# A change to a kernel

A Trainium2 kernel in Tile. Each change is traced through the code before it is run; then its result is given, and at the end why.

## The inputs

From the reference program:

~~~python
kernel_name = 'mk_pixart_resid_d1_seqx_r4_7ef65d'
~~~

The reference program's inputs, by name, type and shape:

~~~text
x: float32 [16, 128, 256]
ctx_1024: float32 [16, 128, 256]
cond_1024: float32 [16, 256]
L0_xcond_ln1_w: float32 [256]
L0_xcond_ln1_b: float32 [256]
L0_xcond_ln2_w: float32 [256]
L0_xcond_ln2_b: float32 [256]
L0_xcond_Wq: float32 [1024, 256]
L0_xcond_Wkv: float32 [2048, 256]
L0_xcond_Wo: float32 [256, 1024]
L0_ffn_router_DE: float32 [256, 8]
L0_ffn_w1_eDF: float32 [8, 256, 704]
L0_ffn_w3_eDF: float32 [8, 256, 704]
L0_ffn_w2_eFD: float32 [8, 704, 256]
L0_ffn_ws1_DF: float32 [256, 704]
L0_ffn_ws3_DF: float32 [256, 704]
L0_ffn_ws2_FD: float32 [704, 256]
~~~

## The kernel

This version passes the check below. Parts that the changes do not touch are left out, as marked.

~~~python
from contextlib import ExitStack
import concourse.bass as bass
import concourse.tile as tile
from concourse import mybir
from concourse.bass import ds, ts
from concourse.masks import make_identity
from concourse._compat import with_exitstack
F32 = mybir.dt.float32
I32 = mybir.dt.int32
AF = mybir.ActivationFunctionType
ALU = mybir.AluOpType
AX = mybir.AxisListType
PSUM = bass.MemoryType.PSUM
Offset = bass.IndirectOffsetOnAxis
P = 128
# ... lines 16 to 37 left out
):
    nc = tc.nc
    B, S, D = x.shape
    INNER = wq_t.shape[1]
    E, F = w1.shape[0], w1.shape[2]
    HD = 64
    H = INNER // HD
    NP = H // 2
    DC = D // P
    NG = B // 2
    FC = F // P
    FR = F - FC * P
# ... lines 50 to 52 left out
    TB = 2 * P
    BL = 32
    NB = P // BL
    NF = FC + 1
# ... lines 57 to 63 left out
    const = ctx.enter_context(tc.tile_pool(name="const", bufs=1))
    keep = ctx.enter_context(tc.tile_pool(name="keep", bufs=1, side="right"))
    mwork = ctx.enter_context(tc.tile_pool(name="mwork", bufs=2, side="right"))
    ps_s = ctx.enter_context(tc.tile_pool(name="ps_s", bufs=2, space=PSUM))
    ps_m = ctx.enter_context(tc.tile_pool(name="ps_m", bufs=3, space=PSUM))
    ps_o = ctx.enter_context(tc.tile_pool(name="ps_o", bufs=1, space=PSUM))
# ... lines 70 to 80 left out
    idle = mwork.tile([P, FC + 1, TB], F32, tag="mid", name="idle")
    nc.vector.memset(idle[:, 0, :], 0.0)
    idle_ps = ps_m.tile([P, TB], F32, tag="mm", name="idle_ps")
# ... lines 84 to 89 left out
    zero = mwork.tile([P, TB], F32, tag="sl", name="zero")
# ... lines 91 to 93 left out
    x_rows = tc.dram_tile([NT, D], F32, name="x_rows")
    h_rows = tc.dram_tile([NT + 1, D], F32, name="h_rows")
    s_rows = tc.dram_tile([NT + 1, D], F32, name="s_rows")
    hT = keep.tile([P, DC, NT], F32, name="hT")
    scores = const.tile([P, B, E], F32, name="scores")
    def newton(pool, v, n, tag):
        half = pool.tile([P, n], F32, tag=tag + "h", name=tag + "h")
        nc.vector.tensor_scalar(half, v, -0.5, None, ALU.mult)
        seed = pool.tile([P, n], I32, tag=tag + "s", name=tag + "s")
        nc.vector.tensor_scalar(seed, v.bitcast(I32), 1, None, ALU.logical_shift_right)
        yi = pool.tile([P, n], I32, tag=tag + "i", name=tag + "i")
        nc.vector.tensor_scalar(yi, seed, -1.0, RSQRT_SEED, ALU.mult, ALU.add)
        y = yi.bitcast(F32)
        for k in range(3):
            a = pool.tile([P, n], F32, tag=tag + "a", name=tag + "a")
            nc.vector.tensor_tensor(a, y, y, ALU.mult)
            nc.vector.tensor_tensor(a, a, half, ALU.mult)
            y1 = pool.tile([P, n], F32, tag=f"{tag}y{k}", name=f"{tag}y{k}")
# ... lines 112 to 119 stand in the diff
        w13 = shared["w13"] = w13.rearrange("p (c f) -> p c f", c=DC)
        a1 = ws1.rearrange("(c p) f -> p c f", p=P)
        a3 = ws3.rearrange("(c p) f -> p c f", p=P)
        nc.gpsimd.dma_start(out=w13[:, :, 0:F], in_=a1)
        nc.gpsimd.dma_start(out=w13[:, :, F : F + FR], in_=a3[:, :, FC * P : F])
        nc.gpsimd.dma_start(out=w13[:, :, F + FR : 2 * F], in_=a3[:, :, 0 : FC * P])
    def load_shared_down():
        wd = shared["wd"] = keep.tile([P, FC + 1, D], F32, name="wsd")
        nc.gpsimd.dma_start(
            out=wd[:, 0:FC, :], in_=ws2[0 : FC * P, :].rearrange("(c p) d -> p c d", p=P)
        )
        nc.gpsimd.memset(wd[0 : P - FR, FC, :], 0.0)
        nc.gpsimd.dma_start(out=wd[P - FR : P, FC, :], in_=ws2[FC * P : F, :])
    def product(t, ps, col):
        for c in range(DC):
            nc.tensor.matmul(
                ps,
                lhsT=shared["w13"][:, c, ds(col, P)],
                rhs=hT[:, c, ts(t, TB)],
# ... lines 139 to 141 left out
    def hidden(t, mid, f):
        sl = mwork.tile([P, TB], F32, tag="sl", name=f"sl_{t}_{f}")
        if f < FC:
            ps = ps_m.tile([P, 2, TB], F32, tag="mm", name=f"p_{t}_{f}")
# ... lines 146 to 148 left out
            nc.vector.tensor_tensor(mid[:, f, :], ps[:, 1, :], sl, ALU.mult)
            return
        ps = ps_m.tile([P, TB], F32, tag="mm", name=f"pr_{t}")
        product(t, ps, FC * P)
        nc.scalar.activation(sl[P - FR : P, :], ps[0:FR, :], AF.Silu)
        nc.vector.tensor_tensor(
            mid[P - FR : P, FC, :], ps[P - FR : P, :], sl[P - FR : P, :], ALU.mult
        )
    def down(t, mid, xr):
        rows = slice(t * TB, (t + 1) * TB)
        py = ps_m.tile([P, 2, D], F32, tag="mm", name=f"ys_{t}")
        for i in range(2):
            for f in range(FC + 1):
                nc.tensor.matmul(
                    py[:, i, :],
                    lhsT=mid[:, f, ts(i, P)],
                    rhs=shared["wd"][:, f, :],
                    start=(f == 0),
                    stop=(f == FC),
                )
        nc.vector.tensor_tensor(xr, py, xr, ALU.add)
        nc.gpsimd.dma_start(out=s_rows[rows, :].rearrange("(b p) d -> p b d", p=P), in_=xr)
    def shared_expert():
        pend = None
        for t in range(NT // TB - 1):
            rows = slice(t * TB, (t + 1) * TB)
            xr = mwork.tile([P, 2, D], F32, tag="xr", name=f"xr_{t}", bufs=3)
            nc.gpsimd.dma_start(out=xr, in_=x_rows[rows, :].rearrange("(b p) d -> p b d", p=P))
            mid = mwork.tile([P, FC + 1, TB], F32, tag="mid", name=f"mid_{t}")
            nc.gpsimd.memset(mid[0 : P - FR, FC, :], 0.0)
            for f in range(FC + 1):
                hidden(t, mid, f)
                yield
            if pend is not None:
                down(*pend)
                yield
            pend = (t, mid, xr)
        yield "last"
# ... lines 187 to 189 left out
    def held(mid):
        t = NT // TB - 1
        xr = mwork.tile([P, 2, D], F32, tag="xr", name=f"xr_{t}", bufs=3)
        nc.gpsimd.memset(mid[0 : P - FR, FC, :], 0.0)
        for f in range(FC + 1):
            hidden(t, mid, f)
            yield
        for i in range(2):
            load = nc.sync.dma_start(out=xr[:, i, :], in_=out[B - 2 + i])
            for s in scattered:
                tc.add_manual_dep(
# ... lines 201 to 203 left out
                    reason="rows of any token may come from any tile",
                )
        for i in range(2):
            py = ps_m.tile([P, D], F32, tag="mm", name=f"ys_{t}_{i}")
            for f in range(FC + 1):
                nc.tensor.matmul(
                    py,
                    lhsT=mid[:, f, ts(i, P)],
                    rhs=shared["wd"][:, f, :],
                    start=(f == 0),
                    stop=(f == FC),
                )
            nc.vector.tensor_tensor(xr[:, i, :], py, xr[:, i, :], ALU.add)
            nc.sync.dma_start(out=out[B - 2 + i], in_=xr[:, i, :])
    def shared_unit():
        return next(stream, None)
    with ExitStack() as at:
        wts = at.enter_context(tc.tile_pool(name="wts", bufs=1))
        work = at.enter_context(tc.tile_pool(name="work", bufs=2))
        small = at.enter_context(tc.tile_pool(name="small", bufs=3))
        xres, tokens = {}, {}
        early = keep.tile([P, DC * 2 * F], F32, tag="late", name="early")
        ctx_rows = early[:, DC * INNER : DC * INNER + 2 * D].rearrange("p (i d) -> p i d", i=2)
        def load_tokens(g):
            b0 = 2 * g
            xres[g] = work.tile([P, 2, D], F32, tag="xres", name=f"xres_{g}", bufs=4)
            nc.sync.dma_start(out=xres[g], in_=x[b0 : b0 + 2].rearrange("b p d -> p b d"))
            tokens[g] = ctx_rows
            nc.sync.dma_start(
                out=tokens[g], in_=lat_ctx[b0 : b0 + 2].rearrange("b p d -> p b d")
            )
        xres[0] = work.tile([P, 2, D], F32, tag="xres", name="xres_0", bufs=4)
# ... lines 236 to 239 left out
        k_sums = wts.tile([P, 3, 2, 256], F32, name="k_sums")
        v_sums = wts.tile([P, 3, 2, 256], F32, name="v_sums")
        wo = wts.tile([P, NP, D], F32, name="wo")
        nc.sync.dma_start(out=xres[0][:, 0, :], in_=x[0])
# ... lines 244 to 254 left out
        nc.sync.dma_start(out=xres[0][:, 1, :], in_=x[1])
# ... lines 256 to 279 left out
        def inputs(g):
            st = {}
            def stats(i):
                if i == 0:
                    st["mv"] = small.tile([P, 4, 2], F32, tag="inmv", name=f"inmv_{g}")
                for k in (2 * i, 2 * i + 1):
                    t = (xres[g] if i == 0 else tokens[g])[:, k % 2, :]
                    s6 = small.tile([P, 6], F32, tag="inst", name=f"inst_{g}_{k}")
                    nc.vector.bn_stats(s6, t)
                    nc.vector.bn_aggr(st["mv"][:, k, :], s6)
            def variances():
                mv = st["mv"]
# ... lines 292 to 296 left out
                st["newton"] = newton(small, v, 4, "j4")
            def iterate(n):
                for _ in range(n):
                    st["r"] = next(st["newton"])
            def scale(i):
                if i == 0:
                    st["z"] = work.tile([P, 2, D], F32, tag="z", name=f"z_{g}", bufs=1)
                for k in (2 * i, 2 * i + 1):
                    t = (xres[g] if i == 0 else tokens[g])[:, k % 2, :]
                    o = (st["z"] if i == 0 else tokens[g])[:, k % 2, :]
                    normed(o, t, (st["mv"][:, k, 0:1], st["r"][:, k : k + 1]))
            def transpose(chunks):
                cs, z = tokens[g], st["z"]
                if chunks[0] == 0:
                    kvTs[g] = work.tile([P, 2 * DC, 2, 2, S], F32, tag="kvT", name=f"kvT_{g}")
                kvT = kvTs[g]
                for c in chunks:
                    pt = ps_m.tile([P, 2, 2, S], F32, tag="mm", name=f"kvt_{g}_{c}")
# ... lines 315 to 335 left out
            return (
                [lambda: stats(0), lambda: stats(1), variances]
                + [lambda: iterate(1)] * 3
                + [lambda: scale(0), lambda: scale(1)],
                transpose,
            )
        def first_inputs(i):
            if i == 0:
                kvTs[0] = work.tile([P, 2 * DC, 2, 2, S], F32, tag="kvT", name="kvT_0")
            pair = (tokens[0][:, i, :], xres[0][:, i, :])
# ... lines 346 to 370 left out
            z = work.tile([P, 2, D], F32, tag="z", name=f"fz_{i}", bufs=1)
            for c in range(DC):
                for k, t in enumerate(pair):
                    normed(z[:, k, ts(c, P)], t[:, ts(c, P)], (mv[:, k, 0:1], r[:, k : k + 1]))
            for c in range(DC):
                pt = [
                    ps_m.tile([P, S], F32, tag="mm", name=f"fkvt_{i}_{c}_0"),
# ... lines 378 to 389 left out
                nc.scalar.activation(
                    kvTs[0][:, c, i, 1, :],
                    pt[1],
                    AF.Identity,
                    bias=mod_b[:, c, i : i + 1],
                    scale=mod_w[:, c, i : i + 1],
                )
        QK = 1.0 / (HD ** 0.5)
        HS = H // 2
# ... lines 399 to 404 left out
        def q_half(g, h):
            qTs[g, h] = half(work, g, h, [P, HC, 2, S], "qT")
# ... lines 407 to 420 left out
        def q_keep(g, j):
            at = 2 * (j % 2)
            nc.scalar.activation(
                qTs[g, j // 2][:, at : at + 2], pqs.pop((g, j)), AF.Copy, scale=QK
            )
        def q_unit(g, j):
            for jj in range(2):
                q_piece(g, j, jj, ps_m, "mm")
# ... lines 429 to 434 left out
        def k_plain(b, h, m):
            g, i = b // 2, b % 2
            if (g, h) not in kTs:
                kTs[g, h] = half(work, g, h, [P, 2, HC, 2 * S], "kT")
            pk = ps_m.tile([P, 2, 2 * S], F32, tag="mm", name=f"pk_{b}_{h}_{m}")
# ... lines 440 to 446 left out
                        stop=(c == DC - 1),
                    )
            nc.scalar.copy(*keys_in_blocks(kTs[g, h][:, i, 2 * m : 2 * m + 2, :], pk))
        def v_plain(b, h, t):
            g, i = b // 2, b % 2
            if (g, h) not in vs:
                vs[g, h] = half(work, g, h, [P, 2, 2, INNER // 2], "v")
            pv = ps_m.tile([P, 512], F32, tag="mm", name=f"pv_{b}_{h}_{t}")
            for c in range(DC):
                nc.tensor.matmul(
                    pv,
                    lhsT=kvTs[g][:, c, i, t, :],
                    rhs=wv[:, c, ts(h, 512)],
                    start=(c == 0),
# ... lines 461 to 475 stand in the diff
            engine.tensor_tensor(blk(2, 1), blk(1, 1), blk(0, 1), ALU.subtract)
            engine.tensor_tensor(blk(2, 0), blk(0, 1), blk(0, 0), ALU.subtract)
            engine.tensor_tensor(blk(3, 0), blk(1, 1), blk(2, 0), ALU.subtract)
            engine.tensor_tensor(blk(3, 1), blk(3, 0), blk(1, 0), ALU.subtract)
        def k_block(h, m, c):
            return wks[2 * h + m][:, c, :]
        def v_block(h, m, c):
            return wv[:, c, ds(h * 512 + m * 256, 256)]
        class Seven:
            def __init__(self, kind, g, h):
                self.kind, self.g, self.h = kind, g, h
                if kind == "k":
                    self.o = kTs[g, h] = half(work, g, h, [P, 2, HC, 2 * S], "kT")
                else:
                    self.o = vs[g, h] = half(work, g, h, [P, 2, 2, INNER // 2], "v")
                self.bank = {}
                block, sums = (k_block, k_sums) if kind == "k" else (v_block, v_sums)
                T = kvTs[g]
                self.pair = {
                    1: (block(h, 0, 0), T[:, 0, 0]),
                    2: (block(h, 0, 1), T[:, 1, 0]),
                    3: (sums[:, 2, h, :], T[:, 1, 1]),
                    4: (block(h, 1, 1), T[:, 3, 1]),
                    5: (sums[:, 0, h, :], T[:, 2, 0]),
                    6: (sums[:, 1, h, :], T[:, 3, 0]),
                    7: (block(h, 1, 0), T[:, 2, 1]),
                }
            def product(self, n, bank, first=True):
                if first and bank not in self.bank:
                    self.bank[bank] = ps_m.tile(
                        [P, 2, 256], F32, tag="mm", name=f"s{self.kind}{bank}_{self.g}_{self.h}"
# ... lines 507 to 531 left out
            def join(self, m, i, bank, op=ALU.add):
                o, b = self.views(m, i, bank)
                if op is ALU.add:
# ... lines 535 to 540 left out
        p_blocks = [
            [
                tc.dram_tile([NB, BL, NB, 2 * (HS // 2) * BL], F32, name=f"p_blocks_{k}_{n}")
# ... lines 544 to 548 left out
        pes, sums, pTs, heads_out, outT = {}, {}, {}, {}, {}
        def logits(u):
            g, i, h = of_step(u)
            pes[u] = work.tile([P, HS, 2 * S], F32, tag="pe", name=f"pe_{u}")
            sums[u] = small.tile([P, HS], F32, tag="sums", name=f"sums_{u}")
            ps = []
            for n in range(2):
                pl = ps_s.tile([P, 2, 2, 2 * S], F32, tag="S", name=f"S_{u}_{n}")
                for j in range(2):
                    k = 2 * n + j
                    for r in range(2):
                        rows = slice(r * HD, (r + 1) * HD)
                        nc.tensor.matmul(
                            pl[:, r, j, :],
                            lhsT=qTs[g, h][rows, k, i, :],
                            rhs=kTs[g, h][rows, i, k, :],
# ... lines 565 to 571 left out
            nc.vector.tensor_reduce(nmx, pl, AX.X, ALU.max, negate=True)
            return nmx
        def exponents(u, n, pl, nmx, which=range(4)):
            for x in which:
                j, r = x // 2, x % 2
                h = 4 * n + x
                nc.scalar.activation(
                    pes[u][:, h, :],
                    pl[:, r, j, :],
                    AF.Exp,
                    bias=nmx[:, r, j : j + 1],
                    accum_out=sums[u][:, h : h + 1],
                )
        def normalise(u, n):
            rs = small.tile([P, 4], F32, tag="rs", name=f"rs_{u}_{n}")
# ... lines 587 to 593 stand in the diff
                nc.vector.transpose(
                    px[:, :, t].rearrange("p j h q -> p h j q"),
                    pes[u][:, ts(n, 4), ts(t, S)].rearrange("p h (j k) -> p h j k", k=BL),
                )
            nc.sync.dma_start(
                out=p_blocks[u % 2][n].rearrange("i k j x -> (i k) (j x)"),
                in_=px.rearrange("p j t h q -> p (j t h q)"),
            )
        def fetch(u):
            pTs[u] = work.tile([P, 2, NB, 2, HS // 2, BL], F32, tag="pT", name=f"pT_{u}")
            for n in range(2):
                nc.sync.dma_start(
                    out=pTs[u][:, n].rearrange("p i t h q -> p i (t h q)"),
                    in_=p_blocks[u % 2][n].rearrange("i k j x -> (k j) i x"),
                )
        def weigh(u):
            g, i, h = of_step(u)
            o = ps_o.tile([P, HC, S], F32, tag="O", name=f"O_{u}")
# ... lines 612 to 622 left out
        def keep_heads(u):
            outT[u] = work.tile([P, HC, S], F32, tag="oT", name=f"oT_{u}", bufs=3)
            nc.scalar.copy(outT[u], heads_out.pop(u))
        def finish_piece(b, n, pool, tag):
            if n == 0:
                pws[b] = pool.tile([P, D], F32, tag=tag, name=f"pw_{b}")
# ... lines 629 to 633 left out
        def finish_add(b):
            xr = xres[b // 2][:, b % 2, :]
            nc.vector.tensor_tensor(xr, pws.pop(b), xr, ALU.add)
        def finish(b):
            for n in range(4):
                finish_piece(b, n, ps_m, "mm")
            finish_add(b)
        def moe_inputs(g):
            b0 = 2 * g
            st = {}
            def stats():
                xr = st["x"] = xres[g]
                rows = slice(b0 * S, (b0 + 2) * S)
                nc.sync.dma_start(
                    out=s_rows[rows, :].rearrange("(b p) d -> p b d", p=P), in_=xr
                )
                mv = small.tile([P, 2, 2], F32, tag="hmv", name=f"hmv_{g}")
                for i in range(2):
                    s6 = small.tile([P, 6], F32, tag="hst", name=f"hst_{g}_{i}")
                    nc.vector.bn_stats(s6, xr[:, i, :])
                    nc.vector.bn_aggr(mv[:, i, :], s6)
                st["mv"] = mv
            def variances():
                v = small.tile([P, 2], F32, tag="hv", name=f"hv_{g}")
                nc.vector.tensor_scalar(v, st["mv"][:, :, 1], EPS, None, ALU.add)
                st["newton"] = newton(small, v, 2, "j2")
            def iterate():
                st["r"] = next(st["newton"])
            def scale():
                st["h"] = work.tile([P, 2, D], F32, tag="z", name=f"h_{g}", bufs=1)
                for i in range(2):
                    normed(st["h"][:, i, :], st["x"][:, i, :], (st["mv"][:, i, 0:1], st["r"][:, i : i + 1]))
                rows = slice(b0 * S, (b0 + 2) * S)
                nc.sync.dma_start(
                    out=h_rows[rows, :].rearrange("(b p) d -> p b d", p=P), in_=st["h"]
                )
                xres.pop(g)
            def transpose():
                h = st["h"]
                ph = ps_m.tile([P, DC, 2, S], F32, tag="mm", name=f"ph_{g}")
# ... lines 674 to 678 left out
            def choose(pool=ps_m, tag="mm"):
# ... lines 680 to 690 left out
            return [stats, variances] + [iterate] * 3 + [scale], transpose, choose
        t_blocks = [
            [tc.dram_tile([4, NB, BL, NB, BL], F32, name=f"t_blocks_{k}_{c}") for c in range(DC)]
            for k in range(2)
        ]
        h_blocks = [
            [tc.dram_tile([2, NB, BL, NB, BL], F32, name=f"h_blocks_{k}_{c}") for c in range(DC)]
            for k in range(2)
        ]
        def norms(gt, gh):
            st = {}
            nt, nh = (4 if gt is not None else 0), (2 if gh is not None else 0)
            def var():
                if "v" not in st:
                    st["v"] = small.tile([P, nt + nh], F32, tag=f"jv{nt + nh}", name=f"jv_{gt}_{gh}")
                return st["v"]
            def t_stats(i):
                if i == 0:
                    st["tmv"] = small.tile([P, 4, 2], F32, tag="inmv", name=f"inmv_{gt}")
                for k in (2 * i, 2 * i + 1):
                    t = (xres[gt] if i == 0 else tokens[gt])[:, k % 2, :]
                    s6 = small.tile([P, 6], F32, tag="inst", name=f"inst_{gt}_{k}")
                    nc.vector.bn_stats(s6, t)
                    nc.vector.bn_aggr(st["tmv"][:, k, :], s6)
            def t_variances():
                v, mv = var(), st["tmv"]
# ... lines 717 to 720 left out
            def h_stats():
                rows = slice(2 * gh * S, (2 * gh + 2) * S)
                xr = xres[gh]
                nc.sync.dma_start(
                    out=x_rows[rows, :].rearrange("(b p) d -> p b d", p=P), in_=xr
                )
                mv = st["hmv"] = small.tile([P, 2, 2], F32, tag="hmv", name=f"hmv_{gh}")
                for i in range(2):
                    s6 = small.tile([P, 6], F32, tag="hst", name=f"hst_{gh}_{i}")
                    nc.vector.bn_stats(s6, xr[:, i, :])
                    nc.vector.bn_aggr(mv[:, i, :], s6)
            def h_variances():
                nc.vector.tensor_scalar(
                    var()[:, nt : nt + 2], st["hmv"][:, :, 1], EPS, None, ALU.add
                )
            def iterate():
                for st["r"] in newton(small, var(), nt + nh, f"j{nt + nh}"):
                    pass
            def t_scale(i):
                if i == 0:
                    st["z"] = work.tile([P, 2, D], F32, tag="z", name=f"z_{gt}", bufs=1)
# ... lines 742 to 760 stand in the diff
                        in_=px[:, c].rearrange("p m j q -> p m (j q)"),
                    )
            def t_fetch():
                kvTs[gt] = work.tile([P, 2 * DC, 2, 2, S], F32, tag="kvT", name=f"kvT_{gt}")
                for c in range(DC):
                    nc.sync.dma_start(
                        out=kvTs[gt][:, c].rearrange("p b t (i q) -> p (b t i) q", q=BL),
                        in_=t_blocks[gt % 2][c].rearrange("m i k j q -> (k j) (m i) q"),
# ... lines 769 to 785 stand in the diff
            def h_turn():
                rows = mwork.tile([P, 2, D], F32, tag="xr", name=f"hx_{gh}", bufs=3)
                px = rows.rearrange("p i d -> p (i d)").rearrange(
                    "p (c m j q) -> p c m j q", c=DC, m=2, j=NB
                )
                for m in range(2):
                    nc.vector.transpose(
                        px[:, :, m],
                        st["h"][:, m, :].rearrange("p (c k j) -> p c j k", c=DC, k=BL),
                    )
                for c in range(DC):
                    nc.sync.dma_start(
                        out=h_blocks[gh % 2][c].rearrange("m i k j q -> (i k) m (j q)"),
                        in_=px[:, c].rearrange("p m j q -> p m (j q)"),
                    )
            def h_fetch():
                cols = ds(2 * gh * S, 2 * S)
                for c in range(DC):
                    nc.sync.dma_start(
                        out=hT[:, c, cols].rearrange("p (m q) -> p m q", q=BL),
                        in_=h_blocks[gh % 2][c].rearrange("m i k j q -> (k j) (m i) q"),
                    )
            return dict(
                t_stats=t_stats, t_variances=t_variances, h_stats=h_stats, h_variances=h_variances,
                iterate=iterate, t_scale=t_scale, t_turn=t_turn, t_fetch=t_fetch, modulate=modulate,
                h_scale=h_scale, h_turn=h_turn, h_fetch=h_fetch,
# ... lines 812 to 814 left out
        def plain_step(u, units, side=(), behind=()):
# ... lines 816 to 829 left out
            normalise(u, 0)
            exponents(u, 1, ps[1], nm)
            unit()
            normalise(u, 1)
            unit()
            for f in side:
                f()
            while len(units) > 1:
                unit()
            turn(u, 0)
            turn(u, 1)
            fetch(u)
            for f in behind:
                f()
# ... lines 844 to 850 stand in the diff
                    f()
            def other(n):
                if n < len(between):
                    between[n]()
                if n in kept:
                    kept[n]()
            ps = logits(u)
# ... lines 858 to 863 stand in the diff
            other(0)
            seven.product(1, "X")
            seven.hold(0, 0, "X")
            exponents(u, 0, ps[0], nm[0], (2, 3))
            aside(0)
            seven.product(5, "Z")
            other(1)
            normalise(u, 0)
            seven.hold(1, 1, "Z")
            seven.product(6, "X", False)
            seven.hold(0, 1, "X")
            exponents(u, 1, ps[1], nm[1])
            aside(1)
            seven.product(2, "Y")
            seven.join(0, 0, "Y")
# ... lines 879 to 891 stand in the diff
            fetch(u)
            aside(3)
            for f in behind:
                f()
            weigh(u - 1)
        def finishing(b):
            return [lambda n=n: finish_piece(b, n, ps_o, "O") for n in range(4)], {3: lambda: finish_add(b)}
        def asking(g, h):
            j = 2 * h
            return (
                [lambda n=n: q_piece(g, j + n // 2, n % 2, ps_o, "O") for n in range(4)],
                {1: lambda: q_keep(g, j), 3: lambda: q_keep(g, j + 1)},
            )
        modulation()
        first_inputs(0)
# ... lines 907 to 916 stand in the diff
            f()
        for j in range(4):
            q_unit(0, j)
        def second_inputs(c):
            transpose([c])
            if c == DC - 1:
                load_tokens(2)
        pairs, choices = {}, {}
        for g in range(NG):
            b0, b1 = 2 * g, 2 * g + 1
            u = 4 * g
            gt, gh = (g + 2 if g + 2 < NG else None), (g - 1 if g else None)
            now = pairs[g] = norms(gt, gh)
# ... lines 930 to 1001 stand in the diff
                )
        choose = [choices.pop(NG - 2)]
        keep_heads(2 * B - 2)
        finish(B - 2)
        for j in range(3):
            shared_unit()
        weigh(2 * B - 1)
        shared_unit()
        keep_heads(2 * B - 1)
        shared_unit()
        finish(B - 1)
        late, h_transpose, last_choose = moe_inputs(NG - 1)
        for i, f in enumerate(late):
            f()
            if i % 2 == 1:
                shared_unit()
        shared_unit()
        h_transpose()
        choose[0]()
        shared_unit()
        last_choose()
    wexp = ctx.enter_context(tc.tile_pool(name="wexp", bufs=1))
    mconst = ctx.enter_context(tc.tile_pool(name="mconst", bufs=1))
    rwork = ctx.enter_context(tc.tile_pool(name="rwork", bufs=3))
    scratch = ExitStack()
    mscratch = scratch.enter_context(tc.tile_pool(name="mscratch", bufs=1))
    w13s = [wexp.tile([P, DC, 2 * F], F32, name=f"w13_{k}") for k in range(3)]
    w2s = [wexp.tile([P, NF, D], F32, name=f"w2_{k}") for k in range(5)]
# ... lines 1030 to 1050 left out
    def slot_table(n, tile_f, row, num, pay, col, there, sent, table, gates, at, name):
# ... lines 1052 to 1066 left out
        pt = ps_o.tile([P, 2, n], F32, tag="O", name=name)
# ... lines 1068 to 1080 left out
        while b < B:
            now, m = there_now, there_now.shape[1]
            if b + m < B:
                there_now = find(b + m)
            for k in range(m):
                nc.tensor.matmul(
                    pt.rearrange("p k j -> p (k j)"),
                    lhsT=now[:, k, :],
# ... lines 1089 to 1097 left out
    def route():
# ... lines 1099 to 1108 left out
        before = mscratch.tile([P, P], F32, name="before")
# ... lines 1110 to 1149 left out
        pc = ps_m.tile([P, 2, B * E], F32, tag="mm", name="counts")
# ... lines 1151 to 1156 left out
        run = prefix(
# ... lines 1158 to 1160 left out
            lambda k, n: mscratch.tile([P, n], F32, tag="run", name=f"run{k}", bufs=2),
# ... lines 1162 to 1178 left out
        nc.vector.tensor_tensor(posf, run, cnt[:, 1, :], ALU.subtract)
# ... lines 1180 to 1188 left out
        def steps(w, length, name, marks):
            o = None
            for k, n, op in marks:
                for _ in range(n // BL):
                    a = mscratch.tile([P, length], F32, name=f"{name}{k}_{op.name}", tag=name, bufs=2)
                    if o is None:
# ... lines 1195 to 1199 left out
        slot = mscratch.tile([P, B], F32, name="slot")
# ... lines 1201 to 1278 left out
    inputs_t = [rwork.tile([P, DC, WMAX], F32, name=f"xT_{k}", bufs=1) for k in range(NREST)]
    x_blocks = tc.dram_tile([DC, 2 * NB, BL, NB, BL], F32, name="x_blocks")
    rests = [[] for _ in range(NTILE - 2 * E)]
    for w in range(NREST):
        at = sum(REST[:w])
        assert at // P == (at + REST[w] - 1) // P
        rests[at // P] += [(w, at % P + i, 2 * P + i) for i in range(0, REST[w], BL)]
    def gather(t, tag="xg"):
        xg = rwork.tile([P, D], F32, tag=tag, name=f"xg_{t}")
# ... lines 1288 to 1298 left out
    def transpose_inputs(t, to):
        xg = xgs.pop(t)
        px = ps_m.tile([P, DC, P], F32, tag="mm", name=f"px_{t}")
        for c in range(DC):
            nc.tensor.transpose(px[:, c, :], xg[:, ts(c, P)], ident)
        nc.vector.tensor_copy(to, px)
    def transpose_pair(pair):
        px = ps_m.tile([P, DC, 2, P], F32, tag="mm", name=f"px_{pair[0]}")
        for i, t in enumerate(pair):
            xg = xgs.pop(t)
            for c in range(DC):
                nc.tensor.transpose(px[:, c, i, :], xg[:, ts(c, P)], ident)
        if pair[0] == 0:
            nc.vector.tensor_copy(
                inputs_t[0][:, :, 0 : 2 * P], px.rearrange("p c i q -> p c (i q)")
            )
            return
        for i, t in enumerate(pair):
            for w, at, to in rests[t - 2 * E]:
                nc.vector.tensor_copy(inputs_t[w][:, :, ds(to, BL)], px[:, :, i, ds(at, BL)])
    def turn_inputs(w):
        for i in range(2):
            t = 2 * w + i
            gate(t)
            px = rwork.tile([P, DC, NB, BL], F32, tag="xp", name=f"xp_{t}")
            nc.vector.transpose(px, xgs.pop(t).rearrange("p (c k j) -> p c j k", c=DC, k=BL))
            nc.sync.dma_start(
                out=x_blocks[:, ts(i, NB)].rearrange("c i k j q -> (i k) c (j q)"),
                in_=px.rearrange("p c j q -> p c (j q)"),
# ... lines 1328 to 1334 left out
    def expert_of(w, engine):
        return engine.value_load(routing["expert"][0:1, w : w + 1], min_val=0, max_val=E - 1)
    def load_up(k, w, engine=nc.sync):
        e = expert_of(w, engine)
        a1, a3 = (a[ds(e, 1)].rearrange("e (c p) f -> p (e c) f", p=P) for a in (w1, w3))
        engine.dma_start(out=w13s[k][:, :, 0:F], in_=a1)
        engine.dma_start(out=w13s[k][:, :, F : F + FR], in_=a3[:, :, FC * P : F])
        engine.dma_start(out=w13s[k][:, :, F + FR : 2 * F], in_=a3[:, :, 0 : FC * P])
    def load_down(k, w, engine=nc.sync):
        e = expert_of(w, engine)
        a2 = w2[ds(e, 1)]
        engine.dma_start(
            out=w2s[k][:, 0:FC, :],
            in_=a2[:, 0 : FC * P, :].rearrange("e (c p) d -> p (e c) d", p=P),
        )
        engine.dma_start(
            out=w2s[k][:, FC, :], in_=a2[:, F - P : F, :].rearrange("e p d -> p (e d)")
        )
    def up(w13, xT, n, mid, f, name):
        if f < FC:
            ps = ps_s.tile([P, 2, 512], F32, tag="S", name=f"u_{name}_{f}")
        else:
            ps = ps_m.tile([P, 1, 512], F32, tag="mm", name=f"ur_{name}")
        sl = mwork.tile([P, WMAX], F32, tag="sl", name=f"rsl_{name}_{f}")[:, 0:n]
        for k, col in enumerate((f * P, F + FR + f * P) if f < FC else (FC * P,)):
# ... lines 1360 to 1367 left out
        if f < FC:
            nc.scalar.activation(sl, ps[:, 0, 0:n], AF.Silu)
            nc.vector.tensor_tensor(mid[:, f, 0:n], ps[:, 1, 0:n], sl, ALU.mult)
        else:
            hi = slice(P - FR, P)
            nc.scalar.activation(sl[hi, :], ps[0:FR, 0, 0:n], AF.Silu)
            nc.vector.tensor_tensor(mid[hi, FC, 0:n], ps[hi, 0, 0:n], sl[hi, :], ALU.mult)
    def stream_rows(t):
        sg = rwork.tile([P, D], F32, tag="sg", name=f"sg_{t}", bufs=6)
# ... lines 1377 to 1385 left out
    def out_rows(t, parts, sg):
        py = ps_m.tile([P, D], F32, tag="mm", name=f"yr_{t}")
        n = max(r.stop for r, _, _ in parts)
        for f in range(NF):
            for rows, mid, wd in parts:
                nc.tensor.matmul(
                    py[rows, :], lhsT=mid[:, f, :], rhs=wd[:, f, :], start=(f == 0), stop=(f == NF - 1)
# ... lines 1393 to 1404 left out
    aside = route()
    while True:
        if next(aside, None) == "chain":
            next(aside, None)
        if shared_unit() == "last":
            break
    for _ in aside:
        pass
    scratch.close()
    hidden_t = ctx.enter_context(tc.tile_pool(name="hidden_t", bufs=1))
    mids = [hidden_t.tile([P, NF, WMAX], F32, name=f"mid_w{k}") for k in range(5)]
    for mid in mids:
        nc.gpsimd.memset(mid[0 : P - FR, FC, :], 0.0)
# ... lines 1418 to 1427 left out
    for w in range(E):
        for f in range(NF):
            up(w13s[w % 3], inputs_t[w % NREST], WINDOWS[w], mids[w % 5], f, f"w{w}")
            if f == 0:
# ... lines 1432 to 1441 left out
                else:
                    shared_unit()
# ... lines 1444 to 1451 left out
    def ending():
        rest = held(mids[E % 5][:, :, 0:TB])
# ... lines 1454 to 1458 left out
    def overflow():
        area = mids[E % 5].rearrange("p f t -> p (f t)")
        used = [0]
        def make(shape, dtype, name):
# ... lines 1463 to 1471 left out
            return o if dtype is F32 else o.bitcast(dtype)
# ... lines 1473 to 1478 left out
        tiles = make([P, E], F32, "tiles")
# ... lines 1480 to 1482 left out
        nc.vector.tensor_tensor(base, upto, tiles, ALU.subtract)
# ... lines 1484 to 1486 left out
        slot = make([P, B], F32, "slot")
# ... lines 1488 to 1513 left out
        kept = {k: routing[k] for k in late}
        routing.update(late)
        mid = mids[E % 5]
        nc.gpsimd.memset(mid[0 : P - FR, FC, :], 0.0)
        for t in range(NOVER):
# ... lines 1519 to 1525 left out
            for f in range(NF):
                up(w13s[0], xT, P, mid, f, f"o{t}")
            out_rows(t, [(slice(0, P), mid[:, :, 0:P], w2s[0])], sg)
        routing.update(kept)
# ... lines 1530 to 1544 left out
def kernel(**inputs):
# ... lines 1546 to 1549 left out
    B, S, D = a["x"].shape
    vecs = np.stack([*a["cond_1024"], *(a[f"L0_xcond_{n}"] for n in ("ln1_w", "ln1_b", "ln2_w", "ln2_b"))])
    feeds = {
        "x": a["x"],
        "lat_ctx": a["ctx_1024"],
        "vecs": vecs.reshape(B + 4, D // P, P).transpose(2, 1, 0),
# ... lines 1556 to 1574 left out
    args["out"] = nc.dram_tensor("out_0_dram", (B, S, D), F32, kind="ExternalOutput").ap()
# ... lines 1576 to 1579 left out
~~~

## The check

Each version is built for the chip and then run in the instruction-level simulator with its race detector on. The run must end, and the outputs must be finite and agree with the reference within bounds. A version can fail by a data race, a semaphore race, a deadlock, NaN or inf, wrong values, a read of memory that it has not written, or a refusal by the build. The simulator fills memory that was never written with NaN and refuses most reads of bytes that still belong to an earlier tile. Tile gives a tile its slot at its first write; tiles of one tag take their slots in the order in which the code first writes them, while other ready work may be reordered; a deadlock over slots is found when the kernel is built.

## Change 1, to the kernel above

~~~diff
--- before.py
+++ after.py
@@ -112,8 +112,8 @@
             nc.vector.scalar_tensor_tensor(y1, a, 1.5, y, ALU.add, ALU.mult)
             y = y1
             yield y
-    def normed(o, i, mr):
-        nc.vector.tensor_scalar(o, i, mr[0], mr[1], ALU.subtract, ALU.mult)
+    def normed(o, i, mr, engine=nc.vector):
+        engine.tensor_scalar(o, i, mr[0], mr[1], ALU.subtract, ALU.mult)
     shared, scattered = {}, []
     def load_shared_up():
         w13 = keep.tile([P, DC * 2 * F], F32, tag="late", name="ws13")
@@ -461,15 +461,14 @@
                     stop=(c == DC - 1),
                 )
             nc.scalar.copy(vs[g, h][:, i, t, :], pv)
-        def weight_sums(block, sums, engine):
-            def op(o, i, j, what):
-                engine.tensor_tensor(o, i, j, what)
-            for h in range(2):
-                s1, s2, s4 = (sums[:, k, h, :] for k in range(3))
-                op(s1, block(h, 1, 0), block(h, 1, 1), ALU.add)
-                op(s2, s1, block(h, 0, 0), ALU.subtract)
-                op(s4, block(h, 0, 1), s2, ALU.subtract)
-                op(block(h, 1, 0), block(h, 0, 0), block(h, 1, 0), ALU.subtract)
+        def weight_sums(block, sums, h, engine):
+            s1, s2, s4 = (sums[:, k, h, :] for k in range(3))
+            engine.tensor_tensor(s1, block(h, 1, 0), block(h, 1, 1), ALU.add)
+            engine.tensor_tensor(s2, s1, block(h, 0, 0), ALU.subtract)
+            engine.tensor_tensor(s4, block(h, 0, 1), s2, ALU.subtract)
+        def weight_difference(block, h, engine):
+            o = block(h, 1, 0)
+            engine.tensor_tensor(o, block(h, 0, 0), o, ALU.subtract)
         def token_sums(g, engine):
             def blk(k, i):
                 return kvTs[g][:, k, i].rearrange("p t s -> p (t s)")
@@ -587,7 +586,7 @@
             nc.vector.reciprocal(rs, sums[u][:, ts(n, 4)])
             for i in range(4):
                 w = pes[u][:, 4 * n + i, :]
-                nc.gpsimd.tensor_scalar(w, w, rs[:, i : i + 1], None, ALU.mult)
+                nc.gpsimd.tensor_scalar(w, w, rs[:, i : i + 1], 1.0, ALU.mult, ALU.mult)
         def turn(u, n):
             px = work.tile([P, NB, 2, HS // 2, BL], F32, tag="px", name=f"px_{u}_{n}")
             for t in range(2):
@@ -742,19 +741,23 @@
                 for k in (2 * i, 2 * i + 1):
                     t = (xres[gt] if i == 0 else tokens[gt])[:, k % 2, :]
                     o = (st["z"] if i == 0 else tokens[gt])[:, k % 2, :]
-                    normed(o, t, (st["tmv"][:, k, 0:1], st["r"][:, k : k + 1]))
-            def t_turn():
-                rows = mwork.tile([P, FC + 1, TB], F32, tag="mid", name=f"tx_{gt}")
-                px = rows.rearrange("p f t -> p (f t)")[:, 0 : 4 * D].rearrange(
-                    "p (c m j q) -> p c m j q", c=DC, m=4, j=NB
-                )
-                for m in range(4):
+                    normed(o, t, (st["tmv"][:, k, 0:1], st["r"][:, k : k + 1]), nc.gpsimd)
+            def t_turn(i):
+                if i == 0:
+                    rows = mwork.tile([P, FC + 1, TB], F32, tag="mid", name=f"tx_{gt}")
+                    st["px"] = rows.rearrange("p f t -> p (f t)")[:, 0 : 4 * D].rearrange(
+                        "p (c m j q) -> p c m j q", c=DC, m=4, j=NB
+                    )
+                px = st["px"]
+                for m in (1 - i, 3 - i):
                     nc.vector.transpose(
                         px[:, :, m],
                         (st["z"] if m % 2 else tokens[gt])[:, m // 2, :].rearrange(
                             "p (c k j) -> p c j k", c=DC, k=BL
                         ),
                     )
+                if i == 0:
+                    return
                 for c in range(DC):
                     nc.sync.dma_start(
                         out=t_blocks[gt % 2][c].rearrange("m i k j q -> (i k) m (j q)"),
@@ -769,17 +772,17 @@
                     )
             def modulate(c):
                 def scaled(o, w, b):
-                    nc.vector.tensor_scalar(o, o, w, b, ALU.mult, ALU.add)
+                    nc.scalar.activation(o, o, AF.Identity, bias=b, scale=w)
                 kvT = kvTs[gt][:, c]
                 scaled(kvT[:, :, 0, :], vec[:, c, C_W1 : C_W1 + 1], vec[:, c, C_B1 : C_B1 + 1])
                 for i in range(2):
                     b = 2 * gt + i
                     scaled(kvT[:, i, 1, :], mod_w[:, c, b : b + 1], mod_b[:, c, b : b + 1])
             def h_scale():
-                h = st["h"] = work.tile([P, 2, D], F32, tag="z", name=f"h_{gh}", bufs=1)
+                h = st["h"] = mwork.tile([P, 2, D], F32, tag="xr", name=f"h_{gh}", bufs=3)
                 for i in range(2):
                     r = st["r"][:, nt + i : nt + i + 1]
-                    normed(h[:, i, :], xres[gh][:, i, :], (st["hmv"][:, i, 0:1], r))
+                    normed(h[:, i, :], xres[gh][:, i, :], (st["hmv"][:, i, 0:1], r), nc.gpsimd)
                 rows = slice(2 * gh * S, (2 * gh + 2) * S)
                 nc.sync.dma_start(out=h_rows[rows, :].rearrange("(b p) d -> p b d", p=P), in_=h)
                 xres.pop(gh)
@@ -844,7 +847,7 @@
             unit()
             if u > 0:
                 weigh(u - 1)
-        def seven_step(u, seven, between=(), kept=(), sides=((), (), (), ()), behind=()):
+        def seven_step(u, seven, between=(), kept=(), sides=((), (), (), ()), behind=(), last=(), fore=()):
             between, kept = list(between), dict(kept)
             def aside(n):
                 for f in sides[n]:
@@ -858,6 +861,8 @@
             if u >= 2 * B - 2:
                 recall_exp()
             keep_heads(u - 2)
+            for f in fore:
+                f()
             nm = [maxima(u, 0, ps[0])]
             exponents(u, 0, ps[0], nm[0], (0, 1))
             nm.append(maxima(u, 1, ps[1]))
@@ -879,13 +884,15 @@
             other(2)
             seven.product(7, "X", False)
             seven.hold(1, 0, "X")
+            aside(2)
             normalise(u, 1)
-            aside(2)
             turn(u, 0)
             seven.join_held()
             other(3)
             seven.product(4, "Y")
             seven.join(1, 0, "Y", ALU.subtract)
+            for f in last:
+                f()
             seven.product(3, "Z", False)
             seven.join(0, 1, "Z")
             turn(u, 1)
@@ -907,10 +914,13 @@
         for h in range(2):
             for m in range(2):
                 k_plain(0, h, m)
+        weight_sums(v_block, v_sums, 1, nc.gpsimd)
+        weight_difference(v_block, 1, nc.gpsimd)
         first_inputs(1)
         tokens.pop(0)
         load_tokens(1)
         later_loads()
+        weight_sums(v_block, v_sums, 0, nc.gpsimd)
         pieces, transpose = inputs(1)
         v_plain(0, 0, 0)
         for f in pieces:
@@ -930,72 +940,86 @@
             had = pairs.pop(g - 1, None)
             if gh is not None:
                 choices[gh] = moe_inputs(gh)[2]
-            def stats():
-                return (
-                    [lambda: now["t_stats"](0), lambda: now["t_stats"](1), now["t_variances"]]
-                    if gt is not None
-                    else []
-                )
-            def roots():
-                h = [now["h_stats"], now["h_variances"]] if gh is not None else []
-                return h + ([now["iterate"]] if gt is not None or gh is not None else [])
-            def scales():
-                if gt is None:
-                    return [], []
-                return (
-                    [lambda: now["t_scale"](0), lambda: now["t_scale"](1)],
-                    [now["t_turn"]],
-                )
+            def on(*names):
+                return [
+                    (lambda name=n: now[name]()) if isinstance(n, str) else (lambda n=n: now[n[0]](n[1]))
+                    for n in names
+                ]
+            t_on = on if gt is not None else (lambda *names: [])
+            h_on = on if gh is not None else (lambda *names: [])
+            roots = on("iterate") if gt is not None or gh is not None else []
+            turns = (t_on(("t_turn", 0)), t_on(("t_turn", 1)), (), ())
+            scaled = t_on(("t_scale", 0), ("t_scale", 1))
             if g == 0:
-                turns = [lambda c=c: second_inputs(c) for c in range(DC)]
+                turn_c = [lambda c=c: second_inputs(c) for c in range(DC)]
                 ks = [lambda m=m: k_plain(1, 0, m) for m in range(2)]
                 plain_step(
                     0,
-                    [ks[0], turns[0], ks[1], turns[1]]
+                    [ks[0], turn_c[0], ks[1], turn_c[1]]
                     + [lambda: v_plain(0, 0, 1), lambda: v_plain(1, 0, 0), lambda: v_plain(1, 0, 1)],
                 )
                 load_shared_down()
+                weight_sums(k_block, k_sums, 0, nc.gpsimd)
+                token_sums(0, nc.gpsimd)
                 plain_step(
                     1,
                     [lambda m=m: k_plain(1, 1, m) for m in range(2)]
                     + [lambda: q_unit(1, 0)],
-                    [lambda: weight_sums(v_block, v_sums, nc.vector), lambda: token_sums(0, nc.gpsimd)],
+                    t_on(("t_stats", 0), ("t_stats", 1), "t_variances"),
                 )
                 ask, kept = asking(1, 0)
                 seven_step(
                     2, Seven("v", 0, 1), ask[2:], {1: kept[3]},
-                    (stats(), (), (), [lambda: weight_sums(k_block, k_sums, nc.vector)]),
-                    [lambda: token_sums(1, nc.gpsimd)],
-                )
-                a, b = scales()
+                    (
+                        (), roots, (),
+                        [lambda: token_sums(1, nc.gpsimd), lambda: weight_difference(k_block, 0, nc.gpsimd)]
+                        + scaled,
+                    ),
+                )
                 ask, kept = asking(1, 1)
-                seven_step(3, Seven("k", 1, 0), ask, kept, (roots(), a, (), b))
+                seven_step(
+                    3, Seven("k", 1, 0), ask, kept, turns,
+                    on("t_fetch")
+                    + [
+                        lambda: weight_difference(v_block, 0, nc.gpsimd),
+                        lambda: weight_sums(k_block, k_sums, 1, nc.gpsimd),
+                        lambda: weight_difference(k_block, 1, nc.gpsimd),
+                    ],
+                )
                 continue
             had_t, had_h = g + 1 < NG, g > 1
             if g + 1 == NG:
                 load_shared_up()
-            s0 = [had["h_scale"], had["h_turn"]] if had_h else []
-            loads = [lambda: load_tokens(g + 2)] if gt is not None else []
-            loads += [had["t_fetch"]] if had_t else []
+            fore = [lambda: load_tokens(g + 2)] if gt is not None else []
             ask, kept = finishing(b0 - 2)
-            seven_step(u, Seven("v", g, 0), ask, kept, (s0[:1], s0[1:], (), ()), loads)
+            seven_step(
+                u, Seven("v", g, 0), ask, kept,
+                ([had["h_turn"]] if had_h else (), (), (), ()),
+                [had["h_fetch"]] if had_h else [],
+                fore=fore,
+            )
             ask, kept = finishing(b0 - 1)
             mod = [lambda: had["modulate"](0), lambda: had["modulate"](1)] if had_t else []
-            late_loads = [had["h_fetch"]] if had_h else []
-            late_loads += [lambda: token_sums(g + 1, nc.gpsimd)] if had_t else []
-            seven_step(u + 1, Seven("k", g, 1), ask, kept, (stats(), mod, (), ()), late_loads)
+            mod += [lambda: token_sums(g + 1, nc.gpsimd)] if had_t else []
+            seven_step(
+                u + 1, Seven("k", g, 1), ask, kept,
+                (t_on(("t_stats", 0)), t_on(("t_stats", 1), "t_variances"), (), mod),
+            )
+            choice = [lambda: choices.pop(g - 2)(ps_m, "mm")] if g - 2 in choices else []
             if g + 1 < NG:
-                a, b = scales()
                 ask, kept = asking(g + 1, 0)
-                if g - 2 in choices:
-                    choices.pop(g - 2)(ps_o, "O")
-                seven_step(u + 2, Seven("v", g, 1), ask, kept, ((), (), (), roots()))
+                seven_step(
+                    u + 2, Seven("v", g, 1), ask, kept,
+                    (h_on("h_stats", "h_variances"), roots, (), ()), scaled, choice,
+                )
                 ask, kept = asking(g + 1, 1)
-                seven_step(u + 3, Seven("k", g + 1, 0), ask, kept, (a, b, (), ()))
+                seven_step(
+                    u + 3, Seven("k", g + 1, 0), ask, kept, turns, t_on("t_fetch") + h_on("h_scale")
+                )
             else:
-                choices.pop(g - 2)(ps_o, "O")
                 seven_step(
-                    u + 2, Seven("v", g, 1), (), {}, ((), (), (), roots()), [shared_unit] * 2
+                    u + 2, Seven("v", g, 1), (), {}, (h_on("h_stats", "h_variances"), roots, (), ()),
+                    [shared_unit] * 2, choice,
                 )
                 plain_step(
                     u + 3, [shared_unit] * 6, [], [now["h_scale"], now["h_turn"], now["h_fetch"]]
~~~

### Trace

1. Hunks in order.
- `normed` gains `engine`.
- `weight_sums` is split per half `h`, and the in-place write of `block(h,1,0)` becomes `weight_difference`.
- `normalise`: the GpSimd `tensor_scalar` gets a second operation, times 1.0.
- `t_scale` and `h_scale` move to GpSimd. `t_turn` is split in two, sharing one "mid" tile.
- `modulate` moves to ScalarE. `h` moves from `work` tag "z" to `mwork` tag "xr" (3 slots).
- `seven_step` gains `last` and `fore`, and `aside(2)` precedes `normalise(u, 1)`.
- The prologue makes the v sums early.
- The schedule moves: loads to `fore`, `t_fetch` to the end of the previous group, choose to `ps_m`/"mm".

2. New operands. `engine.tensor_scalar(o, i, mr[0], mr[1], ...)` on GpSimd takes two `[P,1]` fp32 pointers from `small`, with SBUF data. The old `normalise` already gave GpSimd one pointer scalar. No PSUM operand reaches GpSimd: xres, tokens, z, h, weights and sums all come from SBUF pools. `nc.scalar.activation(o, o, AF.Identity, bias=b, scale=w)` computes scale*in+bias, as the Trainium skill's ScalarE page states, which is the old mult then add. `first_inputs` uses the same form with the `mod_w` and `mod_b` pointers. Multiplying by 1.0 leaves values unchanged.

3. Does any plain product read a `block(h,1,0)` that has already become a difference?
- v, h=1: the difference is in the prologue. The printed `v_plain` calls are (0,0,0), (0,0,1), (1,0,0), (1,0,1), all h=0, columns 0..511; `v_block(1,1,0)` starts at column 768. Its first user is `Seven("v", 0, 1)` in step 2, which wants the difference.
- v, h=0: the difference is behind step 3; the last `v_plain` is in step 0 and `Seven("v",1,0)` is in step 4.
- k, h=0: sums before step 1, difference in step 2's fourth side; the last `k_plain(1,0,m)` is in step 0, and `Seven("k",1,0)` is in step 3.
- k, h=1: behind step 3; `k_plain(1,1,m)` is in step 1 and `Seven("k",1,1)` in step 5.
In each case `s1` reads the old block before the difference. The order holds in all four.

4. Is `wv` loaded before the prologue's `weight_sums(v_block, v_sums, 1, nc.gpsimd)`? It stands before `later_loads()`, while the h=0 sums stand after it. The lines that load `wv` and the body of `later_loads` are left out. The printed lines show only that `wv` is needed by `v_plain(0,0,0)`, after `later_loads()`. This stays open, without evidence of a fault.

5. Token path, g=0, gt=2. `load_tokens(2)` runs in step 0 at c=1; stats in step 1 create `jv` with 4 columns and fill it in `t_variances`; `iterate` in step 2 side 1; `t_scale` in step 2 side 3; `t_turn(0)` and `(1)` in step 3 sides 0 and 1; `t_fetch` behind step 3. `t_turn`: i=0 takes m=1,3 (z), i=1 takes m=0,2 (tokens); all four are written before the DMA loop, which i=0 skips by `return`. The "mid" tile spans two asides and has 2 slots; shared units begin only in the last group, where gt is None. Each read has its writer earlier.

6. `kvTs[2]` is now allocated behind step 3 with, by default, 2 slots. It must take `kvTs[0]`'s slot, whose last reader is `Seven("v",0,1)` in step 2. Middle trip g: `kvTs[g+2]` at u+3, last reader of `kvTs[g]` at u+2. `modulate` and `token_sums(g+1)` run in u+1's side 3, before `Seven("k", g+1, 0)` in u+3. That slot closes.

7. `fore` load in group g: `xres[g+2]`, 4 slots. Live are g-1, g, g+1; `xres[g-2]` was last read by `h_scale` behind group g-1's u+3, so four suffice. `tokens[g+2]` reuses `ctx_rows`, last read by `t_turn(1)` in the previous step; Tile orders that overwrite after the read. Stats follow in u+1.

8. H path. At g=1, gh=0: `finish_add` for both rows is done by u+1's `other(3)`; `h_stats` at u+2 side 0, `iterate` at side 1. There `var()` has 6 columns: 0..3 by `t_variances` in u+1, 4..5 by `h_variances`. In the last group nt=0, and `h_variances` creates the 2-column tile. `h_scale` follows behind u+3, `h_turn` and `h_fetch` in the next step u, and choose for that group in u+2, so `hT` is filled first.

9. PSUM: choose now takes an "mm" tile, 3 slots, while Seven uses X, Y, Z. It runs in `last`, after `seven.join(1, 0, "Y", ALU.subtract)`. The last use of X is `hold(1, 0, "X")`, and no printed product or join uses Y afterwards; Z alone is still open. So slots are obtainable without Z's release. `choose(pool=ps_m, tag="mm")` shows that its tile fits there.

10. "xr" in the last group: is there a slot cycle? `early` is a "late" tile holding DC*INNER + 2*D = 2560 columns with INNER=1024 and D=256, so F is at least 640; the product at column FC*P covers 2*FR = 128, so FR=64. With FC=5, tile 0 has 6 units. Two run behind u+2 and five precede `behind` in the plain step, seven in all: `xr_0` and `xr_1` are then live. `h` takes the third slot, and `hx` needs a fourth. It must wait for `down(0)`, which is later in the code; `h` cannot be released because `h_turn` reads it.

11. Can `down(0)` proceed without `hx`? It comes as unit 13, after units 8 to 12 of tile 1, `finish(B-2)` and two `weigh` calls. Those read `hT` columns 256..511, filled groups earlier, and use "mm" and "O" tiles, and the units write `mid_1`; none reads `hx` or the columns that `h_fetch` writes. The next "xr" tile, `xr_2`, is first written after `down(0)` in code, so tag order does not put it in the way. Its VectorE add can be placed ahead of the blocked transposes, as ready work may be reordered. The suspicion becomes a stall, not a cycle, if the scheduler reaches that far.

12. Closures: `on` binds `n` by default and reads `now` inside the same iteration; `choice` and `mod` also run inside their own. At g=NG-2, `t_on` gives empty lists and the tuples stay iterable. `choices.pop(NG-2)` after the loop still finds its entry, since the last group pops only NG-3.

13. Weighing. No printed line shows a wrong value, an unwritten read or an unordered access. The riskiest new access is `hx` in a tag with three other live tiles, closed by `down(0)` not depending on `hx`; a build-time deadlock is the likeliest failure if that reordering is not reached. Next is the early read of `wv`, which rests on omitted loads. The forecast is a pass, with doubt on those two.

Verdict before the run: it passes the check (chance of passing: 66 in 100).

### Result

The version deadlocked.

~~~text
DeadlockException: Deadlock detected!
Tile hx_6_4249 (needed by I-4250, InstStreamTranspose from kernel.py::795) is waiting for a slot of tag 'xr' of pool 'mwork' (bufs=3); all of that tag's slots are held by h_6_4245, xr_0_4116, xr_1_4222.
Tile p_1_3_4302 (needed by I-4303, InstMatmult from kernel.py::135) is waiting for a slot of tag 'mm' of pool 'ps_m' (bufs=3); all of that tag's slots are held by p_1_1_4257, p_1_2_4294, pw_14_4283.
If the tiles on a line above must be live at the same time, raise bufs= for their tag or give some of them another tag.
  line 1600, in kernel: with tile.TileContext(nc) as tc:
~~~

## Trying a fix

Step 10 found it; step 11 wrongly dismissed it. The first line shows `hx_6` needing a fourth `xr` slot beside `h_6`, `xr_0` and `xr_1`. The second shows `p_1_3` starved of `mm` by `p_1_1`, `p_1_2` and `pw_14`, before `down(0)`. The last pair's `h` needs another tag.

~~~diff
--- before.py
+++ after.py
@@ -780,5 +780,8 @@
                     scaled(kvT[:, i, 1, :], mod_w[:, c, b : b + 1], mod_b[:, c, b : b + 1])
             def h_scale():
-                h = st["h"] = mwork.tile([P, 2, D], F32, tag="xr", name=f"h_{gh}", bufs=3)
+                if gh == NG - 2:
+                    h = st["h"] = work.tile([P, 2, D], F32, tag="z", name=f"h_{gh}", bufs=1)
+                else:
+                    h = st["h"] = mwork.tile([P, 2, D], F32, tag="xr", name=f"h_{gh}", bufs=3)
                 for i in range(2):
                     r = st["r"][:, nt + i : nt + i + 1]
~~~

With `h_6` in `z`, only `xr_0`, `xr_1` and `hx_6` share the three `xr` slots before `down(0)`. The last `z` from `t_scale` is read two groups earlier, and the final `h_7` follows the reads of `h_6`. Earlier groups keep `xr`, and no pool grows. A fault hidden behind the deadlock remains possible, above all the early sums over `wv`, whose loads are left out. A pass is likelier than not. Chance of passing: 77 in 100.

The patched version passed the check.

The pass confirms that the three `xr` slots suffice once `h_6` leaves them, and that no second fault stops this check; the version was not run on a chip. The patch cures the fault and gives up the move from `z` to `xr` for that one tile. "The last pair's `h`" is false: `h_6` has `gh == NG - 2`; the last pair's `h_7`, from `moe_inputs`, was already in `z`.

## Why change 1 failed

The rule: a slot has to be obtainable without work that cannot be placed before the first write that asks for it. `h_turn` reads `h` while it writes `hx`, so the two are live together, beside two shared-expert rows. The row that can be freed first, `xr_0`, waits for `down(0)`, while `xr_1` waits for the later `down` of tile 1. `down(0)` is reached through "mm" tiles whose VectorE readers follow the blocked transposes in the code; likely they were held behind them. Before the change, `h` in "z" left three tiles for three slots.

On a chip. The build stops while the instructions are being ordered, so no program exists and nothing reaches a chip.

The trace in hindsight. Steps 10 and 11 reached the right place. Step 11 then closed it falsely: "Its VectorE add can be placed ahead of the blocked transposes, as ready work may be reordered."

That add was not ready. It needs `ys_0`, a tile of tag "mm" with `bufs=3`, whose first write comes after those of `p_1_1`, `pw_14`, `p_1_2` to `p_1_4` and `pr_1`. To reach it, VectorE would first have to run the multiplies of `hidden` and the add of `finish_add`, all after the transposes in code. "May be reordered" is permission, not a promise. Following the "mm" tag from unit 8 to unit 13 would have shown this.

Step 13 repeated the false closing, "closed by `down(0)` not depending on `hx`", and so ranked a four-for-three slot demand as doubt. Step 4's open point about `wv` is unchanged in the patched version, which passed, so it was no failure of this check.

To carry over. When a change moves a tile to a shared tag, count the live tiles at each first write. If the slot must come from work later in the code, follow every tag and engine that work passes through before counting on reordering.
